# A change to a kernel

A Trainium2 kernel in raw Bass. Each change is traced through the code before it is run; then its result is given, and at the end why.

## The inputs

From the reference program:

~~~python
kernel_name = 'mk_adaln_ffn_d4_seqx_r4_3e25c4'
~~~

The reference program's inputs, by name, type and shape:

~~~text
x: float32 [4, 512, 256]
cond_8: float32 [4, 8]
L0_cond_W_up: float32 [8, 512, 256]
L0_cond_b_up: float32 [8, 512]
L0_cond_W_gate: float32 [8, 512, 256]
L0_cond_b_gate: float32 [8, 512]
L0_cond_W_down: float32 [8, 256, 512]
L0_cond_b_down: float32 [8, 256]
L0_ffn_sim_matrix: float32 [256, 16]
L0_ffn_gates: float32 [16]
L0_ffn_q_proj: float32 [16, 256, 64]
L0_ffn_k_proj: float32 [16, 256, 64]
L0_ffn_v_proj: float32 [16, 256, 64]
L0_ffn_o_proj: float32 [16, 64, 256]
L1_cond_weight: float32 [8, 256, 256]
L1_cond_mask: float32 [256, 256]
L1_cond_bias: float32 [256]
L1_ffn_router_W: float32 [256, 15]
L1_ffn_router_b: float32 [15]
L1_ffn_sW1: float32 [256, 256]
L1_ffn_sb1: float32 [256]
L1_ffn_sW2: float32 [256, 256]
L1_ffn_sb2: float32 [256]
L1_ffn_eW1: float32 [15, 256, 256]
L1_ffn_eb1: float32 [15, 256]
L1_ffn_eW2: float32 [15, 256, 256]
L1_ffn_eb2: float32 [15, 256]
L2_cond_W_base: float32 [256, 256]
L2_cond_b_base: float32 [256]
L2_cond_As: float32 [8, 16, 256]
L2_cond_Bs: float32 [8, 256, 16]
L2_ffn_w_router: float32 [256]
L2_ffn_W1: float32 [256, 1024]
L2_ffn_b1: float32 [1024]
L2_ffn_W2: float32 [1024, 256]
L2_ffn_b2: float32 [256]
L3_cond_skill_gate: float32 [8, 256, 1024]
L3_cond_skill_up: float32 [8, 256, 1024]
L3_cond_skill_down: float32 [8, 1024, 256]
L3_cond_shared_gate: float32 [256, 1024]
L3_cond_shared_up: float32 [256, 1024]
L3_cond_shared_down: float32 [1024, 256]
L3_ffn_gamma1: float32 [256]
L3_ffn_Wq: float32 [256, 256]
L3_ffn_bq: float32 [256]
L3_ffn_Wdown: float32 [256, 64]
L3_ffn_bdown: float32 [64]
L3_ffn_Wup: float32 [64, 512]
L3_ffn_bup: float32 [512]
L3_ffn_Wo: float32 [256, 256]
L3_ffn_bo: float32 [256]
L3_ffn_gamma2: float32 [256]
L3_ffn_Wg: float32 [256, 8]
L3_ffn_bg: float32 [8]
L3_ffn_We: float32 [8, 256, 256]
~~~

## The kernel

This version passes the check below. Parts that the changes do not touch are left out, as marked.

~~~python
from contextlib import ExitStack
import numpy as np
import concourse.bass as bass
from concourse import mybir
ALU = mybir.AluOpType
ACT = mybir.ActivationFunctionType
AX = mybir.AxisListType
F32 = mybir.dt.float32
F32R = mybir.dt.float32r
U32 = mybir.dt.uint32
P = 128
BATCH, T, D = 4, 512, 256
KD = D // P
NT = T // P
# ... lines 15 to 18 left out
QKV = 3 * HD0
# ... lines 20 to 25 left out
HEADS, HD3, L3LAT, E3 = 16, 16, 64, 8
HQ = HEADS // 4
EPS3 = 1e-6
CW, CWE = 1536, 1024
RAW_SLOTS, RAW1_SLOTS, W_SLOTS, W3_SLOTS = 2, 4, 4, 3
PREP_COND, PREP_STEPS = 10, 29
PRIME = 2
# ... lines 33 to 39 left out
CHUNKS = C_L2 + L2_CHUNKS
WIDTHS = ([1024] * 6 + [1536] * 4 + [1024] * 3) * PAIRS + [1024] * TILES1 + [CW2] * L2_CHUNKS
ACT_SPLIT = [C_PAIR * it + c for it in range(PAIRS) for c in range(C_L0C + 2, C_QKV + 2)] + [
    *range(C_L1, CHUNKS)]
Y_LAG = 5
ZERO_SP = 8
TILES3, HID3 = 24, 3
CHUNKS3 = TILES3 // 2
# ... lines 48 to 54 stand in the diff
    c = {6: 0, 9: 1, 14: 2, 17: 3}.get(i)
    return None if b < 2 or c is None else 2 + 4 * (b - 2) + c
class Signal:
    def __init__(self, sem, per_pair, step=1, prime=0):
        self.sem, self.per_pair, self.step, self.prime = sem, per_pair, step, prime
# ... lines 60 to 62 left out
def build(nc, A):
    with ExitStack() as ctx:
        def sb(name, shape, dt=F32):
            return ctx.enter_context(nc.sbuf_tensor(name, shape, dt))
        def sig(name, per_pair, step=1, prime=0):
            return Signal(ctx.enter_context(nc.semaphore(name)), per_pair, step, prime)
# ... lines 69 to 72 left out
        def B(u, i):
            return bank[4 * u + i]
        U = range(2)
        xT = [sb(f"xT{b}", [P, KD, T]) for b in range(BATCH)]
        x_hi = [sb(f"x_hi{u}", [P, KD, T], F32R) for u in U]
        x_lo = [sb(f"x_lo{u}", [P, KD, T], F32R) for u in U]
        h_hi = [sb(f"h_hi{u}", [P, KD, T], F32R) for u in U]
        h_lo = [sb(f"h_lo{u}", [P, KD, T], F32R) for u in U]
        hid_hi = [sb(f"hid_hi{u}", [P, 4, T], F32R) for u in U]
        hid_lo = [sb(f"hid_lo{u}", [P, 4, T], F32R) for u in U]
        F = [sb(f"F{u}", [P, 2, T]) for u in U]
        acc = [sb(f"acc{u}", [P, NT, D]) for u in U]
        G = [sb(f"G{u}", [P, 4 * T]) for u in U]
        base = [sb(f"base{u}", [P, KD, T]) for u in U]
        VW = sb("VW", [P, 2, NT * HEADS * 32])
        raw = [sb(f"raw{i}", [P, CW]) for i in range(RAW_SLOTS)]
        w_hi = [sb(f"w_hi{i}", [P, CW], F32R) for i in range(W3_SLOTS)]
        w_lo = [sb(f"w_lo{i}", [P, CW], F32R) for i in range(W3_SLOTS)]
# ... lines 91 to 95 left out
        K = sb("K", [P, 2176])
        mask1, causal, before = K[:, 0:KD * D], K[:, 512:512 + T], K[:, 1024:1024 + 384 + T]
        b2rows = K[0:E1, 1920:1920 + D]
        raw_s = K[:, 0:CWE]
        ident = sb("ident", [P, P])
        ones = sb("ones", [P, P])
        vecs = sb("vecs", [P, A["vecs"].shape[1]])
        rows = sb("rows", [P, A["rows"].shape[1]])
        NS = A["small"].shape[1]
        small = base[0][:, 0, 0:NS]
        sm_hi = sb("sm_hi", [P, NS], F32R)
        sm_lo = sb("sm_lo", [P, NS], F32R)
        def s2(name, shape, dt=F32):
            return [sb(f"{name}{u}", shape, dt) for u in U]
        lg, pe_, mk, fb, rw = (s2(n, [P, NT, 16]) for n in ("lg", "pexp", "mk", "fb", "rw"))
# ... lines 111 to 113 left out
        st = s2("st", [P, 8, NT])
# ... lines 115 to 131 left out
        V, R, S = A["VEC"], A["ROW"], A["SMALL"]
        def vec(name, m):
            return vecs[:, V[name] + m:V[name] + m + 1]
        def row(name, n):
            return rows[:, R[name]:R[name] + n]
        def small_at(t, name, k, n):
            return t[:, S[name] + k * n:S[name] + (k + 1) * n]
# ... lines 139 to 147 left out
        out_written = sig("out_written", 1, 16)
        l1w_in = sig("l1w_in", 0, 16)
        raw_in = [sig(f"raw_in{i}", 0, 16) for i in range(RAW1_SLOTS)]
        w_hi_ready = sig("w_hi_ready", 0)
        w_hi_act = sig("w_hi_act", 0)
        w_ready = sig("w_ready", 0, prime=PRIME)
# ... lines 154 to 187 left out
        s_in, s_hi, s_ready = (sig("s_in", 0, 16), sig("s_hi", 0), sig("s_ready", 0))
        d3_step = sig("d3_step", TILES3)
        lat_pad = sig("lat_pad", 0)
        base_ready = sig("base_ready", 2)
        ss1, nrm1, rs1, nrm2, rs2 = (sig(n, 1) for n in ("ss1", "nrm1", "rs1", "nrm2", "rs2"))
        rsbc_ready, n3_hi, n3_h = (sig(n, 1) for n in ("rsbc_ready", "n3_hi", "n3_h"))
        n3_F = sig("n3_F", 2)
        q3_ready, q3_sb = (sig(n, 2) for n in ("q3_ready", "q3_sb"))
# ... lines 196 to 201 stand in the diff
        l1_logits, sc_ready = sig_then("l1_logits", 2, "sc_ready", 1)
        l1_exp_in, sc_sb = sig_then("l1_exp_in", 2, "sc_sb", 1)
        l1_exp, sel_ready = sig_then("l1_exp", 2, "sel_ready", 1)
        l1_mask, sig_exp = sig_then("l1_mask", 2, "sig_exp", 1)
# ... lines 206 to 217 left out
        l0_h_hi, kv3_sb = sig_then("l0_h_hi", 4, "kv3_sb", 4)
        l0_sq, sq1 = sig_then("l0_sq", 4, "sq1", 2)
        l0_h, sq2 = sig_then("l0_h", 4, "sq2", 2)
        l0_logits, l3_logits = sig_then("l0_logits", 2, "l3_logits", 1)
        l0_exp_in, l3_exp_in = sig_then("l0_exp_in", 2, "l3_exp_in", 1)
        l0_exp, l3_exp = sig_then("l0_exp", 2, "l3_exp", 1)
        l0_norm, l3_gate = sig_then("l0_norm", 2, "l3_gate", 1)
        l0_rw, base_x = sig_then("l0_rw", 2, "base_x", 1)
        qkv_ready, we_ready = sig_then("qkv_ready", 64, "we_ready", 16)
        qkv_half, we_half = sig_then("qkv_half", 64, "we_half", 16)
        qkv_done, we_done = sig_then("qkv_done", 64, "we_done", 16)
        s0_ready, prod_dve = sig_then("s0_ready", 8, "prod_dve", 16)
        s0_masked, sum_dve = sig_then("s0_masked", 8, "sum_dve", 16)
        s0_max, prod_pool = sig_then("s0_max", 8, "prod_pool", 16)
        s0_p, sum_pool = sig_then("s0_p", 8, "sum_pool", 16)
        mixed, att3_in = sig_then("mixed", 16, "att3_in", 1)
        mixT_ready, o3T_ready = sig_then("mixT_ready", 16, "o3T_ready", 2)
        mix_hi, o3_hi = sig_then("mix_hi", 16, "o3_hi", 2)
        mix_lo, o3_lo = sig_then("mix_lo", 16, "o3_lo", 2)
        s0_pT, att3_exp = sig_then("s0_pT", 8, "att3_exp", 1)
        s0_pT_sb, att3 = sig_then("s0_pT_sb", 8, "att3", 1)
        o0_ready, wo_ready = sig_then("o0_ready", 8, "wo_ready", 2)
        att0, x1_ready = sig_then("att0", 8, "x1_ready", 2)
# ... lines 241 to 258 left out
        prod3 = [quarter3(G[0][:, 1024 * j:1024 * j + 1024]) for j in U]
        prod3_pool = [quarter3(VW[:, 1, 1024 * j:1024 * j + 1024]) for j in U]
        lat_p = [hid_hi[0][:, HID3, :], hid_lo[0][:, HID3, :]]
        l3_hi = hid_hi[1][:].rearrange("p k n -> p (k n)")
        l3_lo = hid_lo[1][:].rearrange("p k n -> p (k n)")
        def special(s):
# ... lines 265 to 273 stand in the diff
        ysb = [F[i % 2][:, i // 2, :] for i in range(4)]
        vrows = VW[:].rearrange("p a (r d) -> p (a r) d", d=D)
        def grow(u, t, j):
            r = TOP1 * t + j
            return vrows[:, r, :] if u == 0 else vrows[:, 12 + r, :] if r < 4 else acc[r // 4 - 1][:, r % 4, :]
        raw1 = [raw[0][:], raw[1][:], VW[:, 0, 0:CW], VW[:, 1, 0:CW]]
        raw1_turns = (TILES1 + RAW1_SLOTS - RAW_SLOTS) // RAW1_SLOTS
        def raw_turn(g):
            if g < C_L1:
                return g // RAW_SLOTS + 1
            return C_L1 // RAW_SLOTS + raw1_turns + (g - C_L1 - TILES1) // RAW_SLOTS + 1
# ... lines 285 to 296 left out
        def tok(t):
            return slice(t * P, (t + 1) * P)
        def mm3(out, sh, sl, mh, ml, first, last, begin=False):
            i = nc.tensor.matmul(out, sh, mh, start=first, stop=False)
            if begin:
                i.then_inc(w_begun.sem, 1)
            nc.tensor.matmul(out, sh, ml, start=False, stop=False)
# ... lines 304 to 309 stand in the diff
            hs, shape = slice(HQ * quarter, HQ * quarter + HQ), [P, HQ, 16, 16]
            if phase == "scores":
                a = q3[w][:, t, hs, :].unsqueeze(2).broadcast_to(shape)
                b = kv3[:, t, 0:D].rearrange("p (g d) -> p g d", d=HD3).unsqueeze(1).broadcast_to(shape)
# ... lines 314 to 319 left out
        def _(sp):
# ... lines 321 to 381 left out
            def dense(n, b):
                if n % CHUNKS3 == 0:
                    for j in U:
                        top3[j] = sp.value_load(cidx[0:1, b:b + 1, j:j + 1], min_val=0, max_val=COND - 1)
                j, c = EXPERTS3[n % CHUNKS3 // 4], n % 4
                sp.wait_ge(*w_ready(0, CHUNKS + n + 1 - RAW_SLOTS))
# ... lines 388 to 397 stand in the diff
            dense(1, 0)
            load_special(0)
            dense(2, 0)
            for b in range(BATCH + 2):
                for i in range(TILES3):
                    n = CHUNKS3 * b + (i + 5) // 2
                    if i % 2 == 1 and n < CHUNKS3 * BATCH:
                        dense(n, n // CHUNKS3)
# ... lines 406 to 415 stand in the diff
            pool.sem_inc(w_ready.sem, PRIME)
            pool.tensor_copy(sm_hi[:], small).then_inc(prep_pool.sem, 1)
            pool.wait_ge(prep_pool.sem, 1)
            pool.tensor_tensor(sm_lo[:], small, sm_hi[:].bitcast(F32), ALU.subtract).then_inc(prep_pool.sem, 1)
            hi_made = [0]
            def split(g):
                s, n = g % W_SLOTS, A["widths"][g]
                if g in ACT_SPLIT:
                    pool.wait_ge(*w_hi_act(0, ACT_SPLIT.index(g) + 1))
                    pool.wait_ge(*w_ready(0, g))
# ... lines 426 to 467 left out
            def dense_lo(n):
                pool.wait_ge(*d3_hi(0, n + 1))
                pool.sem_inc(passed.sem, 1)
                nc.gpsimd.tensor_tensor(w_lo[n % W3_SLOTS][:], raw[n % 2][:], w_hi[n % W3_SLOTS][:].bitcast(F32),
                                        ALU.subtract).then_inc(w_ready.sem, 1)
# ... lines 473 to 479 stand in the diff
                                        ALU.subtract).then_inc(x3_lo.sem, 1)
            def half_sweep(q, h):
                phase, t, k = half3(h)
                if phase == "scores":
                    pool.wait_ge(*q3_sb(q, t // 2 + 1))
                    pool.wait_ge(*kv3_sb(q, t + 1))
                else:
                    pool.wait_ge(*att3(q, 1))
                if h >= 2:
                    pool.wait_ge(*sum_pool(q, h - 1))
                elif q >= 1:
                    pool.wait_ge(*sum_pool(q - 1, 15 + h))
                product3(nc.gpsimd, prod3_pool[h % 2], 2 + k, q % 2, phase, t).then_inc(prod_pool.sem, 1)
            x_lo3(0)
# ... lines 494 to 500 stand in the diff
                    if i % 2 == 0 and 2 <= n < CHUNKS3 * BATCH:
                        dense_lo(n)
                    for h in range(16):
                        if HALF_SLOT[h] == i and 0 <= q < BATCH:
                            half_sweep(q, h)
                        if HALF_SLOT[h] == i + TILES3 and 0 <= p < BATCH:
                            half_sweep(p, h)
                    if special_at(b, i) is not None:
                        special_lo(special_at(b, i))
                    if i == 6 and 1 <= b < BATCH - 1:
                        x_lo3(b + 1)
                    if i == 15 and p >= 0:
                        pool.wait_ge(*g2_h(p, 2))
# ... lines 514 to 519 stand in the diff
            pe.sem_inc(w_begun.sem, PRIME)
            pe.wait_ge(prep.sem, PREP_COND + 1)
            for k in range(KD):
                mm = nc.tensor.matmul(bank[0][:, 0:E0], ones[:], simn[:, k, :], start=k == 0, stop=k == KD - 1)
            mm.then_inc(prep_pe.sem, 1)
            pe.wait_ge(prep.sem, PREP_STEPS)
            def weights(g):
                pe.wait_ge(*w_ready(0, g + 1))
                return w_hi[g % W_SLOTS], w_lo[g % W_SLOTS]
            for it in range(PAIRS):
                g0 = C_PAIR * it
                for cc in range(2):
                    for u in U:
                        if cc == 0:
                            pe.wait_ge(*x_pair(it, u + 1))
                        wh, wl = weights(g0 + C_L0C + 2 * cc + u)
# ... lines 536 to 545 left out
                for u in U:
                    wh, wl = weights(g0 + C_L0C + 4 + u)
# ... lines 548 to 565 left out
                for g in range(8):
                    wh, wl = weights(g0 + C_QKV + g // 2)
# ... lines 568 to 829 left out
            def l3_up(b, i):
                g, ml = TILES3 * b + i, i % 2
                n = g // 2
                pe.wait_ge(*w_ready(0, CHUNKS + n + 1))
                if i == 0:
                    pe.wait_ge(*x3_lo(b, 1))
                wh, wl = w_hi[n % W3_SLOTS], w_lo[n % W3_SLOTS]
                for kind, ready, free in ((0, g3_ready, g3_gelu), (1, u3_ready, g3_hid)):
                    if g >= 2:
                        pe.wait_ge(*free(0, g - 1))
                    else:
                        pe.wait_ge(*wbc_sb(2 + ml, 1))
                    for k in range(KD):
                        cols = slice(512 * kind + D * k + P * ml, 512 * kind + D * k + P * ml + P)
                        mm = mm3(PB[ml][kind][:], wh[:, cols], wl[:, cols], x_hi[b % 2][:, k, :], x_lo[b % 2][:, k, :],
                                 k == 0, k == KD - 1)
                    mm.then_inc(ready.sem, 1)
            def l3_down(g):
                b, i, ml, n = g // TILES3, g % TILES3, g % 2, g // 2
                wh, wl = w_hi[n % W3_SLOTS], w_lo[n % W3_SLOTS]
                pe.wait_ge(*g3_hid(0, g + 1))
                if i == 0 and b < 2:
                    pe.wait_ge(*x2_done(2 + b, 1))
                elif i == 0 and b == 2:
                    pe.wait_ge(*kv3_sb(0, 4))
                elif i == 0:
                    pe.wait_ge(*x_final(b - 3, 2))
                for m in range(KD):
                    cols = slice(1024 + D * ml + P * m, 1024 + D * ml + P * m + P)
                    mm = mm3(B(b % 2, 2 + m)[:], wh[:, cols], wl[:, cols], hid_hi[0][:, g % HID3, :],
                             hid_lo[0][:, g % HID3, :], i == 0, i == TILES3 - 1)
                mm.then_inc(d3_step.sem, 1)
# ... lines 862 to 867 left out
            def queries(w, tp, dst):
                for t in (2 * tp, 2 * tp + 1):
                    for k in range(KD):
                        cols = slice(D * k, D * k + D)
                        mm = mm3(dst[:, D * (t % 2):D * (t % 2) + D], h_hi[w][:, k, tok(t)], h_lo[w][:, k, tok(t)],
                                 l3_hi[:, cols], l3_lo[:, cols], k == 0, k == KD - 1)
                mm.then_inc(q3_ready.sem, 1)
            def keys_values(t, dst):
                cols = slice(640, 640 + 2 * D)
                mm3(dst[:], lat_p[0][:, tok(t)], lat_p[1][:, tok(t)], l3_hi[:, cols], l3_lo[:, cols],
                    True, True).then_inc(kv3_ready.sem, 1)
# ... lines 879 to 915 left out
            def finish3(p, i, x, y):
# ... lines 917 to 953 left out
            def experts3(p, j, dst):
                w, c, t = p % 2, j // 4, j % 4
                _, wh, wl = special(2 + c)
                if t == 0:
                    pe.wait_ge(*s_ready(0, 2 + 4 * p + c + 1))
                if j == 0 and p < BATCH - 1:
                    pe.wait_ge(*kv3_sb(p + 1, 4))
                elif j == 1:
                    pe.wait_ge(*l3_exp_in(p, 1))
                elif j >= 2:
                    pe.wait_ge(*we_done(p, j - 1))
                for k in range(KD):
                    cols = slice(512 * k, 512 * k + 512)
# ... lines 967 to 985 stand in the diff
                              (before, "before"), (mask1, "mask1")):
                act.dma_start(dst, A[name]).then_inc(const_in.sem, 16)
            act.wait_ge(const_in.sem, 16 * 9)
            act.wait_ge(prep.sem, PREP_COND)
            nc.scalar.activation(cexp[:], cexp[:], ACT.Exp).then_inc(prep_act.sem, 1)
            nc.scalar.activation(sg[:], row("gates", E0), ACT.Exp, scale=-1.0).then_inc(prep_act.sem, 1)
            act.wait_ge(prep_pe.sem, 1)
            nc.scalar.activation(cs, bank[0][:, 0:E0], ACT.Sqrt).then_inc(prep_act.sem, 1)
            for b in range(BATCH):
                act.dma_start(xT[b][:], A["x"][b]).then_inc(x_in[b].sem, 16)
            nc.scalar.activation(zeros, mask1, ACT.Copy, scale=0.0).then_inc(zeros_made.sem, 1)
# ... lines 997 to 1132 left out
            for b in range(BATCH):
                u = b % 2
                for m in range(8):
# ... lines 1136 to 1159 left out
                    if m == 5:
                        act.wait_ge(*sel_ready(b, 1))
                        nc.scalar.activation(st[u][:, 6, :], st[u][:, 3, :], ACT.Exp,
                                             scale=-1.0).then_inc(sig_exp.sem, 1)
                act.wait_ge(*wbc_ready(b, 1))
                nc.scalar.activation(G[u][:, T:2 * T], B(u, 0)[:], ACT.Copy).then_inc(wbc_sb.sem, 1)
            def dense_hi(n):
                act.wait_ge(*raw_in[n % 2](0, raw_turn(CHUNKS + n)))
                if n < W3_SLOTS:
                    act.wait_ge(*f2_down(BATCH - 1, 2 * n + 2))
                else:
                    act.wait_ge(*d3_step(0, 2 * (n + 1 - W3_SLOTS)))
                nc.scalar.activation(w_hi[n % W3_SLOTS][:], raw[n % 2][:], ACT.Copy).then_inc(d3_hi.sem, 1)
            def special_hi(s):
                n, hi, _ = special(s)
                p, c = (s - 2) // 4, (s - 2) % 4
# ... lines 1176 to 1186 stand in the diff
                act.wait_ge(*kv3_ready(q, t + 1))
                nc.scalar.activation(kv3[:, t, :], src[:], ACT.Copy).then_inc(kv3_sb.sem, 1)
            def attention3_before(q, i, x, y):
                w = q % 2
                if i == 2:
                    act.wait_ge(*d3_step(q, TILES3))
                    if q >= 2:
                        act.wait_ge(*out_written(0, q - 1))
                    for m in range(KD):
                        nc.scalar.activation(F[w][:, m, :], (x, y)[m][:], ACT.Square).then_inc(sq1.sem, 1)
# ... lines 1197 to 1212 left out
            def attention3_after(q, i):
                w = q % 2
                if i == 4:
                    act.wait_ge(*n3_F(q, 2))
                    nc.scalar.activation(h_hi[w][:], F[w][:], ACT.Copy).then_inc(n3_hi.sem, 1)
                if i == 19:
                    act.wait_ge(*att3_in(q, 1))
                    nc.scalar.activation(att3_p[w], att3_p[w], ACT.Exp,
                                         scale=float(HD3) ** -0.5).then_inc(att3_exp.sem, 1)
            def finish3_before(p, i, x, y):
                w = p % 2
                if i == 5:
                    for m in range(KD):
                        act.wait_ge(*o3T_ready(p, m + 1))
                        nc.scalar.activation(h_hi[w][:, m, :], (x, y)[m][:], ACT.Copy).then_inc(o3_hi.sem, 1)
                if i == 11:
                    act.wait_ge(*l3_logits(p, 1))
                    root(st[w][:, 1, :], y[:, 0:NT]).then_inc(nrm2.sem, 1)
            def finish3_after(p, i):
                w = p % 2
                if i == 7:
                    act.wait_ge(*x1_ready(p, 2))
                    for m in range(KD):
                        nc.scalar.activation(h_hi[w][:, m, :], base[w][:, m, :], ACT.Identity,
                                             scale=vec("gamma2", m)).then_inc(g2_hi.sem, 1)
                    for m in range(KD):
                        nc.scalar.activation(F[w][:, m, :], base[w][:, m, :], ACT.Square).then_inc(sq2.sem, 1)
# ... lines 1240 to 1246 stand in the diff
                    g, n = TILES3 * b + i, CHUNKS3 * b + i // 2 + 1
                    if 0 <= q < BATCH:
                        attention3_before(q, i, x, y)
                    if 0 <= p < BATCH:
                        finish3_before(p, i, x, y)
# ... lines 1252 to 1254 left out
                    if b < BATCH:
# ... lines 1256 to 1262 left out
                        if g >= HID3:
                            act.wait_ge(*d3_step(0, g + 1 - HID3))
                        elif g == 0:
                            act.wait_ge(*f2_down(BATCH - 2, 8))
                        nc.scalar.activation(hid_hi[0][:, g % HID3, :], PB[g % 2][1][:], ACT.Copy).then_inc(g3_hi.sem, 1)
                    if next_chunk and b > 0:
                        dense_hi(n)
                    if 0 <= q < BATCH:
                        attention3_after(q, i)
                    if 0 <= p < BATCH:
                        finish3_after(p, i)
                    if special_at(b, i) is not None:
# ... lines 1275 to 1280 stand in the diff
            done = [0]
            def prepare(ins):
                done[0] += 1
                ins.then_inc(prep.sem, 1)
                dve.wait_ge(prep.sem, done[0])
# ... lines 1286 to 1313 left out
            at = slice(S["sim"], S["sim"] + KD * E0)
# ... lines 1315 to 1319 left out
            for it in range(PAIRS):
# ... lines 1321 to 1591 left out
                for u in U:
                    dve.wait_ge(*sh_out(it, u + 1))
                    for m in range(KD):
                        ins = v.tensor_tensor(xT[2 * it + u][:, m, :], xT[2 * it + u][:, m, :], B(u, m)[:], ALU.add)
# ... lines 1596 to 1647 left out
            def add_experts(b):
                dve.wait_ge(*accT_ready(b, 1))
                for m in range(KD):
                    ins = v.tensor_tensor(xT[b][:, m, :], xT[b][:, m, :], B(b % 2, 2 + m)[:], ALU.add)
# ... lines 1652 to 1696 left out
            def add_ffn(b):
# ... lines 1698 to 1701 left out
                for m in range(KD):
                    step(v.scalar_tensor_tensor(F[u][:, m, :], B(u, 2 + m)[:], vec("b2", m), G[u][:, T:2 * T],
                                                ALU.add, ALU.mult))
                    ins = v.tensor_tensor(xT[b][:, m, :], xT[b][:, m, :], F[u][:, m, :], ALU.add)
# ... lines 1706 to 1748 left out
            def step3(ins):
                steps3[0] += 1
                ins.then_inc(dve3_step.sem, 1)
                dve.wait_ge(dve3_step.sem, steps3[0])
# ... lines 1753 to 1768 left out
            def product(q, h):
                phase, t, k = half3(h)
                if phase == "scores":
                    dve.wait_ge(*q3_sb(q, t // 2 + 1))
                    dve.wait_ge(*kv3_sb(q, t + 1))
                elif h == 8:
                    dve.wait_ge(*att3(q, 1))
                if h >= 2:
                    dve.wait_ge(*sum_dve(q, h - 1))
                elif q >= 1:
                    dve.wait_ge(*sum_dve(q - 1, 15 + h))
                product3(v, prod3[h % 2], k, q % 2, phase, t).then_inc(prod_dve.sem, 1)
# ... lines 1781 to 1784 left out
            def sum_own(q, h):
                dve.wait_ge(*prod_dve(q, h + 1))
                sum3(q, h, prod3[h % 2], h % 2).then_inc(sum_dve.sem, 1)
            def sum_of_pool(q, h):
                dve.wait_ge(*prod_pool(q, h + 1))
                sum3(q, h, prod3_pool[h % 2], 2 + h % 2).then_inc(sum_pool.sem, 1)
            def heads3(col):
                return col.unsqueeze(3).broadcast_to([P, NT, HEADS, HEADS])
            def softmax3_in(q):
                w = q % 2
                dve.wait_ge(*sum_dve(q, 8))
                dve.wait_ge(*sum_pool(q, 8))
                step3(v.tensor_reduce(lg[w][:], att3_p[w], AX.X, ALU.max))
                v.tensor_tensor(att3_p[w], att3_p[w], heads3(lg[w][:]), ALU.subtract).then_inc(att3_in.sem, 1)
            def softmax3(q):
                w = q % 2
                dve.wait_ge(*att3_exp(q, 1))
                step3(v.tensor_reduce(pe_[w][:], att3_p[w], AX.X, ALU.add))
                step3(v.reciprocal(mk[w][:], pe_[w][:]))
                v.tensor_tensor(att3_p[w], att3_p[w], heads3(mk[w][:]), ALU.mult).then_inc(att3.sem, 1)
# ... lines 1805 to 1842 left out
                step3(v.tensor_tensor(lgu, lgu, row("bg", E3).unsqueeze(1).broadcast_to([P, NT, E3]), ALU.add))
# ... lines 1844 to 1856 left out
            def finish3_first(p, i, x, y):
# ... lines 1858 to 1868 left out
                        v.scalar_tensor_tensor(base[w][:, m, :], (x, y)[m][:], vec("bo", m), base[w][:, m, :],
                                               ALU.add, ALU.add).then_inc(x1_ready.sem, 1)
# ... lines 1871 to 1883 left out
            def finish3_second(p, i, x, y):
                w = p % 2
                if i == 8:
                    for m in range(KD):
                        dve.wait_ge(*g2_hi(p, m + 1))
                        v.scalar_tensor_tensor(h_lo[w][:, m, :], base[w][:, m, :], vec("gamma2", m),
                                               h_hi[w][:, m, :].bitcast(F32), ALU.mult,
                                               ALU.subtract).then_inc(g2_h.sem, 1)
                for j in range(16):
                    if max(WE_SLOT[j], 12) == i:
                        experts3(p, j, (x, y)[j % 2])
            def experts3(p, j, src):
                w, c, t = p % 2, j // 4, j % 4
                out = acc[w][:, t, :]
                dve.wait_ge(*we_ready(p, j + 1))
                if c == 0:
                    v.tensor_scalar(out, src[:, 0:D], rw[w][:, t, 0:1], None, ALU.mult).then_inc(we_half.sem, 1)
                else:
                    dve.wait_ge(*we_done(p, j - 3))
                    v.scalar_tensor_tensor(out, src[:, 0:D], rw[w][:, t, 2 * c:2 * c + 1], out, ALU.mult,
                                           ALU.add).then_inc(we_half.sem, 1)
# ... lines 1905 to 1911 stand in the diff
                    if b < BATCH:
                        gated(b, i)
                    if 0 <= p < BATCH:
                        finish3_first(p, i, x, y)
# ... lines 1916 to 1924 left out
                    for h in range(16):
                        r = q if HALF_SLOT[h] == i else p if HALF_SLOT[h] == i + TILES3 else -1
                        if 0 <= r < BATCH:
                            sum_own(r, h)
                            if h % 8 > 0:
                                sum_of_pool(r, h - 1)
                    if 0 <= q < BATCH:
# ... lines 1932 to 1937 stand in the diff
        return w.reshape(-1, P, w.shape[-1]).transpose(1, 0, 2)
    def side(*parts):
        return np.concatenate([p.reshape(p.shape[0], -1) for p in parts], axis=1)
    def percol(v):
# ... lines 1942 to 2005 left out
        at = np.cumsum([0] + [p.shape[1] for _, p in parts]).tolist()
# ... lines 2007 to 2017 left out
    A = {n: nc.dram_tensor(f"in_{n}", a.shape, F32, kind="ExternalInput").ap() for n, a in arrays.items()}
    A["out"] = nc.dram_tensor("out_x", (BATCH, P, KD, T), F32, kind="ExternalOutput").ap()
    for n, m in (("xs", ROWS1), ("ys", TILES1 * SLOTS1)):
        A[n] = nc.dram_tensor(n, (m, D), F32, kind="Internal").ap()
# ... lines 2022 to 2028 left out
~~~

## The check

Each version is built for the chip and then run in the instruction-level simulator with its race detector on. The run must end, and the outputs must be finite and agree with the reference within bounds. A version can fail by a data race, a semaphore race, a deadlock, NaN or inf, wrong values, a read of memory that it has not written, or a refusal by the build. The simulator fills memory that was never written with NaN and refuses most reads of bytes that still belong to an earlier tile. The race detector takes semaphore waits and drains, with what follows from them, as order. Queue order serves between TensorE's matmuls and transposes, except in the row-tile case below; on another engine it does not order a compute instruction's write after an earlier compute instruction's read, whatever the distance. It also counts as data races, when nothing orders them, two engines on one PSUM bank and 32-partition quadrant, reads included; two matmuls from different row tiles of one tiling mode into one bank and quadrant; and two Pool instructions in which different Q7 cores both read or both write the same 16 partitions, the cores being counted from each operand's start partition. A wait on an engine's compute instruction covers its earlier compute instructions. Most reads of SBUF or PSUM bytes last written under another tensor's name are refused, padding included.

## Change 1, to the kernel above

~~~diff
--- before.py
+++ after.py
@@ -48,7 +48,7 @@
 EXPERTS3 = (2, 0, 1)
 HALF_SLOT = [*range(10, 18), *range(20, 28)]
 WE_SLOT = [11, 12, 12, 13, 13, 14, 14, 15, 16, 16, 17, 18, 18, 19, 20, 20]
-SPECIALS = 2 + 4 * BATCH
+SPECIALS = 2 + 4 * (BATCH - 1)
 def special_at(b, i):
     if b == 0:
         return {4: 0, 9: 1}.get(i)
@@ -196,6 +196,7 @@
         lat_ready, lat_hi, lat_lo = (sig(n, 1) for n in ("lat_ready", "lat_hi", "lat_lo"))
         g2_hi, g2_h = (sig(n, 2) for n in ("g2_hi", "g2_h"))
         acc3T_ready, x_final = (sig("acc3T_ready", 2), sig("x_final", 2))
+        we_summed = sig("we_summed", 0)
         l1c_ready, l2c_ready = sig_then("l1c_ready", 4, "l2c_ready", 2)
         l1c_hi, l2c_hi = sig_then("l1c_hi", 4, "l2c_hi", 2)
         l1c_h, l2c_h = sig_then("l1c_h", 4, "l2c_h", 2)
@@ -265,9 +266,15 @@
             if s < 2:
                 at = slice(0, 640) if s == 0 else slice(640, 640 + 1024)
                 return (640, 1024)[s], l3_hi[:, at], l3_lo[:, at]
+            if s >= SPECIALS - 2:
+                i = s - (SPECIALS - 2)
+                return CWE, w_hi[i][:, 0:CWE], w_lo[i][:, 0:CWE]
             if s % 2 == 0:
                 return CWE, w_last[:, 0:CWE], w_last[:, CWE:2 * CWE]
             return CWE, we_hi[:], w_last[:, 2 * CWE:3 * CWE]
+        raw_special = [SPECIALS - 3, SPECIALS - 2]
+        def special_raw(s):
+            return raw[raw_special.index(s)] if s in raw_special else raw_s
         hrow = [G[u][:, 0:NT * D].rearrange("p (t d) -> p t d", t=NT) for u in U]
         earlier = base[1][:, 1, 384:512]
         xt = [base[i % 2][:, i // 2, :].rearrange("p (s d) -> p s d", s=2) for i in range(4)]
@@ -304,6 +311,16 @@
             return nc.tensor.matmul(out, sl, mh, start=False, stop=last)
         PB = [(B(0, 0), B(0, 1)), (B(1, 0), B(1, 1))]
         gelu3 = [G[1][:, 512 * i:512 * i + T] for i in U]
+        LQ, LP = BATCH - 1, BATCH - 2
+        WQ = LQ % 2
+        mlp_x, mlp_y, att_x, att_y = B(1, 2), B(1, 3), B(0, 2), B(0, 3)
+        sum_bank = [B(0, 0), B(0, 1)]
+        scaled = [G[1][:, 512 * i:512 * i + 2 * D] for i in U]
+        out_bank = [B(1, 0), B(1, 1)]
+        we_bank = [mlp_y, att_x, att_y, mlp_x]
+        halves = [slice(0, 2 * P), slice(2 * P, 4 * P)]
+        def of_half(a):
+            return a.rearrange("p (m n) -> p m n", m=KD)
         def half3(h):
             return ("scores", "values")[h // 8], h % 8 // 2, h % 2
         def product3(eng, dst, quarter, w, phase, t):
@@ -388,10 +405,16 @@
                 sp.dma_start(raw[n % 2][:], A["shared"][c] if j == 2 else A["skill"][bass.ds(top3[j], 1), c]
                              ).then_inc(raw_in[n % 2].sem, 16)
             def load_special(s):
-                if s > 0:
+                n, to = special(s)[0], raw_s
+                if s in raw_special:
+                    g = CHUNKS + CHUNKS3 * BATCH - 2 + raw_special.index(s)
+                    sp.wait_ge(*w_ready(0, g + 1))
+                    to = raw[g % 2]
+                elif s == SPECIALS - 1:
+                    sp.wait_ge(*s_ready(0, s - 2))
+                elif s > 0:
                     sp.wait_ge(*s_ready(0, s))
-                n = special(s)[0]
-                sp.dma_start(raw_s[:, 0:n], A["l3q"] if s == 0 else A["l3ko"] if s == 1 else A["l3e"][(s - 2) % 4]
+                sp.dma_start(to[:, 0:n], A["l3q"] if s == 0 else A["l3ko"] if s == 1 else A["l3e"][(s - 2) % 4]
                              ).then_inc(s_in.sem, 16)
             top3 = [None, None]
             dense(0, 0)
@@ -406,10 +429,13 @@
                     s = special_at(b, i)
                     if s is not None and s + 1 < SPECIALS:
                         load_special(s + 1)
-                    if b >= 2 and i == TILES3 - 1:
+                    if 2 <= b < BATCH + 1 and i == TILES3 - 1:
                         sp.wait_ge(*x_final(b - 2, 2))
                         sp.dma_start(A["out"][b - 2], base[b % 2][:]).then_inc(out_written.sem, 16)
-            sp.wait_ge(*out_written(0, BATCH))
+            for c in U:
+                sp.wait_ge(*x_final(LQ, c + 1))
+                sp.dma_start(A["out"][LQ][:, :, halves[c]], base[WQ][:, :, halves[c]]).then_inc(out_written.sem, 16)
+            sp.wait_ge(*out_written(0, BATCH + 1))
         @block.gpsimd
         def _(pool):
             pool.wait_ge(const_in.sem, 16 * 9)
@@ -473,7 +499,7 @@
             def special_lo(s):
                 n, hi, lo = special(s)
                 pool.wait_ge(*s_hi(0, s + 1))
-                nc.gpsimd.tensor_tensor(lo, raw_s[:, 0:n], hi.bitcast(F32), ALU.subtract).then_inc(s_ready.sem, 1)
+                nc.gpsimd.tensor_tensor(lo, special_raw(s)[:, 0:n], hi.bitcast(F32), ALU.subtract).then_inc(s_ready.sem, 1)
             def x_lo3(b):
                 pool.wait_ge(*x3_hi(b, 1))
                 nc.gpsimd.tensor_tensor(x_lo[b % 2][:], xT[b][:], x_hi[b % 2][:].bitcast(F32),
@@ -494,7 +520,7 @@
             dense_lo(0)
             x_lo3(1)
             dense_lo(1)
-            for b in range(BATCH + 2):
+            for b in range(BATCH):
                 q, p = b - 1, b - 2
                 for i in range(TILES3):
                     n = CHUNKS3 * b + i // 2 + 1
@@ -514,6 +540,26 @@
                         pool.wait_ge(*sq2(p, 2))
                         nc.gpsimd.tensor_tensor(base[p % 2][:], base[p % 2][:], xT[p][:],
                                                 ALU.add).then_inc(base_x.sem, 1)
+            for h in range(12, 16):
+                half_sweep(LP, h)
+            special_lo(10)
+            special_lo(11)
+            special_lo(12)
+            for h in range(2):
+                half_sweep(LQ, h)
+            special_lo(13)
+            for h in range(2, 8):
+                half_sweep(LQ, h)
+            pool.wait_ge(*g2_h(LP, 2))
+            pool.wait_ge(*sq2(LP, 2))
+            nc.gpsimd.tensor_tensor(base[LP % 2][:], base[LP % 2][:], xT[LP][:], ALU.add).then_inc(base_x.sem, 1)
+            for h in range(8, 16):
+                half_sweep(LQ, h)
+            for c in U:
+                pool.wait_ge(*g2_h(LQ, 2 * c + 2))
+                pool.wait_ge(*sq2(LQ, c + 1))
+                nc.gpsimd.tensor_tensor(base[WQ][:, :, halves[c]], base[WQ][:, :, halves[c]], xT[LQ][:, :, halves[c]],
+                                        ALU.add).then_inc(base_x.sem, 1)
         @block.tensor
         def _(pe):
             pe.wait_ge(const_in.sem, 16 * 9)
@@ -967,19 +1013,129 @@
                     mm = mm3(dst[:], h_hi[w][:, k, tok(t)], h_lo[w][:, k, tok(t)], wh[:, cols], wl[:, cols],
                              k == 0, k == KD - 1)
                 mm.then_inc(we_ready.sem, 1)
-            for b in range(BATCH + 2):
+            for b in range(BATCH):
                 q, p = b - 1, b - 2
                 x, y = B((b - 1) % 2, 2), B((b - 1) % 2, 3)
                 for i in range(TILES3):
                     g = TILES3 * b + i
-                    if b < BATCH:
-                        l3_up(b, i)
-                    if 2 <= g < TILES3 * BATCH + 2:
+                    l3_up(b, i)
+                    if g >= 2:
                         l3_down(g - 2)
-                    if 0 <= q < BATCH:
+                    if 0 <= q:
                         attention3(q, i, x, y)
-                    if 0 <= p < BATCH:
+                    if 0 <= p:
                         finish3(p, i, x, y)
+            def last_experts(p, n, c, t, dst):
+                _, wh, wl = special(2 + 4 * LP + c)
+                pe.wait_ge(*s_ready(0, 2 + 4 * LP + c + 1))
+                for k in range(KD):
+                    cols = slice(512 * k, 512 * k + 512)
+                    mm = mm3(dst[:], h_hi[p % 2][:, k, tok(t)], h_lo[p % 2][:, k, tok(t)], wh[:, cols], wl[:, cols],
+                             k == 0, k == KD - 1)
+                mm.then_inc(we_ready.sem, 1)
+            def experts_lp(*js):
+                for j in js:
+                    pe.wait_ge(*(we_done(LP, j - 3) if j >= 4 else kv3_sb(LQ, 4)))
+                    last_experts(LP, j, j % 4, j // 4, we_bank[j % 4])
+                    if j >= 2:
+                        sum_lp(j - 2)
+            def sum_lp(j):
+                t, c = j // 4, j % 4
+                pe.wait_ge(*we_done(LP, j + 1))
+                for e in U:
+                    for m in range(KD):
+                        mm = nc.tensor.matmul(sum_bank[m][:, tok(t)], scaled[j % 2][:, D * e + P * m:D * e + P * m + P],
+                                              ident[:], start=c == 0 and e == 0, stop=c == 3 and e == 1)
+                mm.then_inc(we_summed.sem, 1)
+            def experts_lq(c, *js):
+                for j in js:
+                    n = 8 * c + j
+                    pe.wait_ge(*(we_done(LQ, n - 3) if n >= 4 else x_final(LP, 2) if n >= 2 else we_done(LP, 16)))
+                    last_experts(LQ, n, j // 2, 2 * c + j % 2, we_bank[(n + 2) % 4])
+            def heads_half(c):
+                pe.wait_ge(*l3_exp_in(LP, 1))
+                pe.wait_ge(*sum_dve(LQ, 12 + 4 * c))
+                pe.wait_ge(*sum_pool(LQ, 12 + 4 * c))
+                for m in range(KD):
+                    for j in U:
+                        mm = nc.tensor.transpose(out_bank[c][:, 2 * P * m + P * j:2 * P * m + P * j + P],
+                                                 acc[WQ][:, 2 * c + j, P * m:P * m + P], ident[:])
+                mm.then_inc(o3T_ready.sem, 1)
+            def wo_half(c):
+                pe.wait_ge(*o3_lo(LQ, c + 1))
+                for m in range(KD):
+                    for k in range(KD):
+                        cols = slice(1152 + D * k + P * m, 1152 + D * k + P * m + P)
+                        mm = mm3(out_bank[c][:, 2 * P * m:2 * P * m + 2 * P], l3_hi[:, cols], l3_lo[:, cols],
+                                 h_hi[WQ][:, k, halves[c]], h_lo[WQ][:, k, halves[c]], k == 0, k == KD - 1)
+                mm.then_inc(wo_ready.sem, 1)
+            def gate_half(c):
+                pe.wait_ge(*sq2(LQ, c + 1))
+                pe.wait_ge(*x1_ready(LQ, 2 * c + 2))
+                for j in U:
+                    for k in range(KD):
+                        nc.tensor.matmul(out_bank[c][:, j:j + 1], F[LP % 2][:, k, tok(2 * c + j)], ones[:, 0:1],
+                                         start=k == 0, stop=k == KD - 1)
+                pe.wait_ge(*g2_h(LQ, 2 * c + 2))
+                for j in U:
+                    for k in range(KD):
+                        at = tok(2 * c + j)
+                        mm = mm3(out_bank[c][:, 64 + E3 * j:64 + E3 * j + E3], h_hi[WQ][:, k, at], h_lo[WQ][:, k, at],
+                                 small_at(sm_hi, "wg", k, E3), small_at(sm_lo, "wg", k, E3), k == 0, k == KD - 1)
+                mm.then_inc(l3_logits.sem, 1)
+            def sums_transposed(c):
+                pe.wait_ge(*we_done(LQ, 8 * c + 8))
+                pe.wait_ge(*l3_exp_in(LQ, c + 1))
+                for m in range(KD):
+                    for j in U:
+                        mm = nc.tensor.transpose(out_bank[c][:, 2 * P * m + P * j:2 * P * m + P * j + P],
+                                                 acc[WQ][:, 2 * c + j, P * m:P * m + P], ident[:])
+                mm.then_inc(acc3T_ready.sem, 1)
+            l3_down(TILES3 * BATCH - 2)
+            l3_down(TILES3 * BATCH - 1)
+            attention3(LQ, 2, att_x, att_y)
+            attention3(LQ, 3, att_x, att_y)
+            pe.wait_ge(*n3_h(LQ, 1))
+            for k in range(KD):
+                cols = slice(512 + L3LAT * k, 512 + L3LAT * k + L3LAT)
+                mm = mm3(att_x[0:L3LAT, :], l3_hi[:, cols], l3_lo[:, cols], h_hi[WQ][:, k, :], h_lo[WQ][:, k, :],
+                         k == 0, k == KD - 1)
+            mm.then_inc(lat_ready.sem, 1)
+            queries(WQ, 0, att_y)
+            queries(WQ, 1, mlp_x)
+            pe.wait_ge(*lat_lo(LQ, 1))
+            keys_values(0, mlp_y)
+            keys_values(1, att_x)
+            pe.wait_ge(*q3_sb(LQ, 1))
+            keys_values(2, att_y)
+            pe.wait_ge(*q3_sb(LQ, 2))
+            keys_values(3, mlp_x)
+            pe.wait_ge(*sum_dve(LP, 16))
+            pe.wait_ge(*sum_pool(LP, 16))
+            for m in range(KD):
+                for t in range(NT):
+                    mm = nc.tensor.transpose(out_bank[m][:, tok(t)], acc[LP % 2][:, t, P * m:P * m + P], ident[:])
+                mm.then_inc(o3T_ready.sem, 1)
+            finish3(LP, 6, *out_bank)
+            finish3(LP, 10, *out_bank)
+            experts_lp(*range(13))
+            heads_half(0)
+            wo_half(0)
+            experts_lp(13, 14, 15)
+            sum_lp(14)
+            sum_lp(15)
+            for m in range(KD):
+                pe.sem_inc(acc3T_ready.sem, 1)
+            gate_half(0)
+            experts_lq(0, 0, 1, 2, 3)
+            heads_half(1)
+            wo_half(1)
+            experts_lq(0, 4, 5, 6, 7)
+            gate_half(1)
+            experts_lq(1, 0, 1, 2, 3)
+            sums_transposed(0)
+            experts_lq(1, 4, 5, 6, 7)
+            sums_transposed(1)
         @block.scalar
         def _(act):
             for dst, name in ((small, "small"), (cond_er[:], "cond_er"), (b2rows, "b2rows"), (causal, "causal"),
@@ -1176,11 +1332,13 @@
                 act.wait_ge(*s_in(0, s + 1))
                 if s < 4:
                     act.wait_ge(*f2_down(BATCH - 1, 8))
+                elif s >= SPECIALS - 2:
+                    act.wait_ge(*d3_step(0, TILES3 * BATCH))
                 elif c < 2:
                     act.wait_ge(*we_ready(p - 1, 4 * c + 12))
                 else:
                     act.wait_ge(*we_ready(p, 4 * c - 4))
-                nc.scalar.activation(hi, raw_s[:, 0:n], ACT.Copy).then_inc(s_hi.sem, 1)
+                nc.scalar.activation(hi, special_raw(s)[:, 0:n], ACT.Copy).then_inc(s_hi.sem, 1)
             def root(dst, src):
                 return nc.scalar.activation(dst, src, ACT.Sqrt, scale=1.0 / D, bias=vec("eps", 0))
             def keys_values_out(q, t, src):
@@ -1240,7 +1398,7 @@
                 if i == 11:
                     act.wait_ge(*l3_exp_in(p, 1))
                     nc.scalar.activation(pe_[w][:, :, 0:E3], lg[w][:, :, 0:E3], ACT.Exp).then_inc(l3_exp.sem, 1)
-            for b in range(BATCH + 2):
+            for b in range(BATCH):
                 q, p = b - 1, b - 2
                 x, y = B((b - 1) % 2, 2), B((b - 1) % 2, 3)
                 for i in range(TILES3):
@@ -1275,6 +1433,63 @@
                         special_hi(special_at(b, i))
                     if i == 5 and 1 <= b < BATCH - 1:
                         nc.scalar.activation(x_hi[(b + 1) % 2][:], xT[b + 1][:], ACT.Copy).then_inc(x3_hi.sem, 1)
+            def scale_lp(*js):
+                for j in js:
+                    t, c = j // 4, j % 4
+                    act.wait_ge(*we_ready(LP, j + 1))
+                    act.wait_ge(*l3_gate(LP, 1))
+                    if j >= 2:
+                        act.wait_ge(*we_summed(0, j - 1))
+                    for e, done in ((0, we_half), (1, we_done)):
+                        nc.scalar.activation(scaled[j % 2][:, D * e:D * e + D], we_bank[j % 4][:, D * e:D * e + D], ACT.Copy,
+                                             scale=rw[LP % 2][:, t, 2 * c + e:2 * c + e + 1]).then_inc(done.sem, 1)
+            def heads_rounded(c):
+                act.wait_ge(*o3T_ready(LQ, c + 1))
+                nc.scalar.activation(h_hi[WQ][:, :, halves[c]], of_half(out_bank[c][:]), ACT.Copy).then_inc(o3_hi.sem, 1)
+            def norm_rounded(c):
+                act.wait_ge(*x1_ready(LQ, 2 * c + 2))
+                for m in range(KD):
+                    nc.scalar.activation(h_hi[WQ][:, m, halves[c]], base[WQ][:, m, halves[c]], ACT.Identity,
+                                         scale=vec("gamma2", m)).then_inc(g2_hi.sem, 1)
+                nc.scalar.activation(F[LP % 2][:, :, halves[c]], base[WQ][:, :, halves[c]], ACT.Square
+                                     ).then_inc(sq2.sem, 1)
+            def gate_roots(c):
+                act.wait_ge(*l3_logits(LQ, c + 1))
+                root(st[WQ][:, 1, 2 * c:2 * c + 2], out_bank[c][:, 0:2]).then_inc(nrm2.sem, 1)
+            def gate_exps(c):
+                act.wait_ge(*l3_exp_in(LQ, c + 1))
+                nc.scalar.activation(pe_[WQ][:, 2 * c:2 * c + 2, 0:E3], lg[WQ][:, 2 * c:2 * c + 2, 0:E3],
+                                     ACT.Exp).then_inc(l3_exp.sem, 1)
+            attention3_before(LQ, 2, mlp_x, mlp_y)
+            attention3_before(LQ, 3, att_x, att_y)
+            special_hi(10)
+            attention3_after(LQ, 4)
+            special_hi(11)
+            special_hi(12)
+            attention3_before(LQ, 8, att_x, att_y)
+            act.wait_ge(*prod_dve(LP, 16))
+            act.wait_ge(*prod_pool(LP, 16))
+            keys_values_out(LQ, 0, mlp_y)
+            keys_values_out(LQ, 1, att_x)
+            keys_values_out(LQ, 2, att_y)
+            keys_values_out(LQ, 3, mlp_x)
+            finish3_before(LP, 5, *out_bank)
+            finish3_after(LP, 7)
+            special_hi(13)
+            finish3_before(LP, 11, *out_bank)
+            finish3_after(LP, 11)
+            scale_lp(*range(5))
+            attention3_after(LQ, 19)
+            scale_lp(*range(5, 13))
+            heads_rounded(0)
+            scale_lp(13, 14, 15)
+            norm_rounded(0)
+            gate_roots(0)
+            gate_exps(0)
+            heads_rounded(1)
+            norm_rounded(1)
+            gate_roots(1)
+            gate_exps(1)
         @block.vector
         def _(dve):
             v = nc.vector
@@ -1905,7 +2120,7 @@
                 dve.wait_ge(*we_half(p, j + 1))
                 v.scalar_tensor_tensor(out, src[:, D:2 * D], rw[w][:, t, 2 * c + 1:2 * c + 2], out, ALU.mult,
                                        ALU.add).then_inc(we_done.sem, 1)
-            for b in range(BATCH + 2):
+            for b in range(BATCH):
                 q, p = b - 1, b - 2
                 x, y = B((b - 1) % 2, 2), B((b - 1) % 2, 3)
                 for i in range(TILES3):
@@ -1932,6 +2147,135 @@
                         attention3_second(q, i)
                     if 0 <= p < BATCH:
                         finish3_second(p, i, x, y)
+            def sweep(q, h):
+                product(q, h)
+                sum_own(q, h)
+            def experts_lq(c, *js):
+                for j in js:
+                    n, e, t = 8 * c + j, j // 2, 2 * c + j % 2
+                    src, out = we_bank[(n + 2) % 4], acc[WQ][:, t, :]
+                    dve.wait_ge(*we_ready(LQ, n + 1))
+                    if e == 0:
+                        v.tensor_scalar(out, src[:, 0:D], rw[WQ][:, t, 0:1], None, ALU.mult).then_inc(we_half.sem, 1)
+                    else:
+                        dve.wait_ge(*we_done(LQ, n - 1))
+                        v.scalar_tensor_tensor(out, src[:, 0:D], rw[WQ][:, t, 2 * e:2 * e + 1], out, ALU.mult,
+                                               ALU.add).then_inc(we_half.sem, 1)
+                    dve.wait_ge(*we_half(LQ, n + 1))
+                    v.scalar_tensor_tensor(out, src[:, D:2 * D], rw[WQ][:, t, 2 * e + 1:2 * e + 2], out, ALU.mult,
+                                           ALU.add).then_inc(we_done.sem, 1)
+            def heads_residue(c):
+                dve.wait_ge(*o3_hi(LQ, c + 1))
+                v.tensor_tensor(h_lo[WQ][:, :, halves[c]], of_half(out_bank[c][:]), h_hi[WQ][:, :, halves[c]].bitcast(F32),
+                                ALU.subtract).then_inc(o3_lo.sem, 1)
+            def x1_half(c):
+                dve.wait_ge(*wo_ready(LQ, c + 1))
+                for m in range(KD):
+                    v.scalar_tensor_tensor(base[WQ][:, m, halves[c]], out_bank[c][:, 2 * P * m:2 * P * m + 2 * P],
+                                           vec("bo", m), base[WQ][:, m, halves[c]], ALU.add,
+                                           ALU.add).then_inc(x1_ready.sem, 1)
+            def norm_residue(c):
+                for m in range(KD):
+                    dve.wait_ge(*g2_hi(LQ, 2 * c + m + 1))
+                    v.scalar_tensor_tensor(h_lo[WQ][:, m, halves[c]], base[WQ][:, m, halves[c]], vec("gamma2", m),
+                                           h_hi[WQ][:, m, halves[c]].bitcast(F32), ALU.mult,
+                                           ALU.subtract).then_inc(g2_h.sem, 1)
+            def gate_in_half(c):
+                at, n = slice(2 * c, 2 * c + 2), [P, 2, E3]
+                lgu = lg[WQ][:, at, 0:E3]
+                dve.wait_ge(*nrm2(LQ, c + 1))
+                step3(v.reciprocal(st[WQ][:, 2, at], st[WQ][:, 1, at]))
+                step3(v.tensor_tensor(lgu, out_bank[c][:, 64:64 + 2 * E3].rearrange("p (t e) -> p t e", t=2),
+                                      st[WQ][:, 2, at].unsqueeze(2).broadcast_to(n), ALU.mult))
+                step3(v.tensor_tensor(lgu, lgu, row("bg", E3).unsqueeze(1).broadcast_to(n), ALU.add))
+                step3(v.tensor_reduce(st[WQ][:, 0, at], lgu, AX.X, ALU.max))
+                v.tensor_tensor(lgu, lgu, st[WQ][:, 0, at].unsqueeze(2).broadcast_to(n),
+                                ALU.subtract).then_inc(l3_exp_in.sem, 1)
+            def gate_half(c):
+                at = slice(2 * c, 2 * c + 2)
+                pu = pe_[WQ][:, at, 0:E3]
+                dve.wait_ge(*l3_exp(LQ, c + 1))
+                step3(v.tensor_reduce(st[WQ][:, 3, at], pu, AX.X, ALU.add))
+                step3(v.reciprocal(st[WQ][:, 4, at], st[WQ][:, 3, at]))
+                step3(v.tensor_tensor(st[WQ][:, 4, at], st[WQ][:, 4, at], st[WQ][:, 2, at], ALU.mult))
+                v.tensor_tensor(rw[WQ][:, at, 0:E3], pu, st[WQ][:, 4, at].unsqueeze(2).broadcast_to([P, 2, E3]),
+                                ALU.mult).then_inc(l3_gate.sem, 1)
+                dve.wait_ge(*l3_gate(LQ, c + 1))
+            def final_half(c):
+                dve.wait_ge(*base_x(LQ, c + 1))
+                dve.wait_ge(*acc3T_ready(LQ, c + 1))
+                v.tensor_tensor(base[WQ][:, :, halves[c]], base[WQ][:, :, halves[c]], of_half(out_bank[c][:]),
+                                ALU.add).then_inc(x_final.sem, 1)
+            sweep(LP, 12)
+            sum_of_pool(LP, 11)
+            sweep(LP, 13)
+            attention3_first(LQ, 3, att_x, att_y)
+            sum_of_pool(LP, 12)
+            sweep(LP, 14)
+            attention3_first(LQ, 4, att_x, att_y)
+            sum_of_pool(LP, 13)
+            product(LP, 15)
+            attention3_first(LQ, 5, att_x, att_y)
+            sum_own(LP, 15)
+            sum_of_pool(LP, 14)
+            sum_of_pool(LP, 15)
+            attention3_first(LQ, 8, att_x, att_y)
+            attention3_first(LQ, 9, mlp_x, mlp_y)
+            sweep(LQ, 0)
+            finish3_first(LP, 6, *out_bank)
+            sweep(LQ, 1)
+            sum_of_pool(LQ, 0)
+            finish3_first(LP, 7, *out_bank)
+            sweep(LQ, 2)
+            sum_of_pool(LQ, 1)
+            finish3_second(LP, 8, *out_bank)
+            sweep(LQ, 3)
+            sum_of_pool(LQ, 2)
+            sweep(LQ, 4)
+            sum_of_pool(LQ, 3)
+            finish3_first(LP, 11, *out_bank)
+            sweep(LQ, 5)
+            sum_of_pool(LQ, 4)
+            finish3_first(LP, 12, *out_bank)
+            sweep(LQ, 6)
+            sum_of_pool(LQ, 5)
+            sweep(LQ, 7)
+            sum_of_pool(LQ, 6)
+            sum_of_pool(LQ, 7)
+            softmax3_in(LQ)
+            softmax3(LQ)
+            sweep(LQ, 8)
+            for h in range(9, 12):
+                sweep(LQ, h)
+                sum_of_pool(LQ, h - 1)
+            sum_of_pool(LQ, 11)
+            sweep(LQ, 12)
+            heads_residue(0)
+            sweep(LQ, 13)
+            sum_of_pool(LQ, 12)
+            x1_half(0)
+            sweep(LQ, 14)
+            sum_of_pool(LQ, 13)
+            norm_residue(0)
+            sweep(LQ, 15)
+            sum_of_pool(LQ, 14)
+            finish3_first(LP, 23, *sum_bank)
+            sum_of_pool(LQ, 15)
+            gate_in_half(0)
+            gate_half(0)
+            experts_lq(0, 0, 1)
+            heads_residue(1)
+            experts_lq(0, 2, 3)
+            x1_half(1)
+            experts_lq(0, 4, 5)
+            norm_residue(1)
+            experts_lq(0, 6, 7)
+            gate_in_half(1)
+            gate_half(1)
+            experts_lq(1, 0, 1, 2, 3)
+            final_half(0)
+            experts_lq(1, 4, 5, 6, 7)
+            final_half(1)
 def layouts(i):
     f = {}
     def cols(w):
~~~

### Trace

1. Hunks in order.
 - SPECIALS becomes 14.
 - `we_summed` is new.
 - `special` puts s=12, 13 in `w_hi[0..1]`/`w_lo[0..1]`; `special_raw` puts s=11, 12 in `raw[0]`, `raw[1]`.
 - Constants: LQ=3, LP=2, WQ=1, and bank names.
 - SP: `load_special` has new waits and targets; the last output goes out in halves.
 - Pool: the loop is cut to b<4, then a tail.
 - PE: loop cut and a tail, with `sum_bank`, `out_bank`, `we_bank` and `pe.sem_inc(acc3T_ready.sem, 1)`.
 - ACT: a wait for s>=12, loop cut, tail.
 - DVE: loop cut, tail.

2. Do the special indices still agree? The SP loop remains `range(BATCH + 2)`. b=3 gives s=6..9 and loads 7..10; b=4 gives s=10..13 and loads 11, 12, 13; at s=13, 14 < 14 is false; b=5 loads nothing. ACT and Pool take 10..13 in their tails. The numbers are consistent.

3. Are the raw buffers the same on both sides? s=11 waits `w_ready` for dense chunk 46 and goes to `raw[g % 2]`; `special_raw` reads `raw[0]`. The two agree if CHUNKS is even; the lines defining its terms are left out. The wait covers `dense_lo(46)`, the last reader of that slot, and that in turn follows `dense_hi(46)` through `d3_hi`. s=13 returns to `raw_s` after `s_ready(0, 11)`, which is the end of `special_lo(10)`. The bytes are safe.

4. Does `s_in` still name which load has landed? Before, every load s>0 waited `s_ready(0, s)`, so special s-1 had been loaded, rounded and subtracted before load s was issued: one DMA in flight. Now load 10 waits `s_ready(0, 10)`. Load 11 waits only `w_ready(0, CHUNKS+47)`, and load 12 `w_ready(0, CHUNKS+48)`. All increment `s_in` by 16. ACT's `special_hi(10)` does `act.wait_ge(*s_in(0, 11))`, that is 176.

5. Values by hand: loads 0..9 give 160, known complete through `s_ready` 10. Loads 10, 11, 12 can then bring the value to 208. The 176 can be reached by load 11's sixteen increments, or a mix with load 10's. Is there an order by some other path? Between load 10 (SP b=3, i=17) and load 11 (b=4, i=6) SP waits `x_final(1, 2)` for output 1. That is DVE work of p=1 inside b=3. The only consumer that waits for `s_in` 176 is `special_hi(10)`, placed after ACT's b loop and after two `attention3_before(LQ, ...)` calls. `w_ready` for chunks 46 and 47 comes from `dense_lo` at b=3, i=18 and 20, with no `s_in` wait after special 9's. Nothing printed orders load 10's completion before load 11's issue.

6. Can the SP queue itself order them? The Trainium skill's DMA page says completion is not FIFO per issuing engine, and that two in-flight DMAs on one semaphore may fill each other's counts; it asks for one semaphore per in-flight slot. This kernel's `raw_in` list follows that, one semaphore per slot. So the wait at 176 can be met by different increments. The waits for 11 (192) and 12 (208) have the same trouble: load 13 issues after `special_lo(10)`, which does not prove 11 or 12 landed.

7. `w_hi[0]`, `w_hi[1]` for specials 12, 13: `act.wait_ge(*d3_step(0, TILES3 * BATCH))` covers all 96 down steps, so all matmul reads of these slots are over. `special_lo` follows `s_hi`, so `w_lo` is covered as well.

8. Is `scaled` free? It is G[1][:, 0:1024], under `gelu3`. ACT's first write waits `we_ready(LP, 1)`; PE issues that after the last `l3_down`, which waited `g3_hid` 96. Reuse waits `we_summed(0, j-1)`: for j=2 one, that is `sum_lp(0)`. The slot is free.

9. `sum_lp` groups: for t, start at c=0, e=0, stop at c=3, e=1, eight matmuls per m into columns of tok(t). Groups in one bank run one after another, each finished before the next start clears bits. Values stand.

10. PE then does `pe.sem_inc(acc3T_ready.sem, 1)` twice after `sum_lp(15)`, without a wait for `we_summed` 16. DVE's `finish3_first(LP, 23, *sum_bank)` is meant to read `sum_bank` behind that signal; its body is left out. The Trainium skill's PSUM page says an increment on a sequencer instruction is no completion signal for matmuls. The check's rule is that a wait on an engine's compute instruction covers its earlier compute instructions, and a `sem_inc` is not one. The `sem_inc` is a possible second fault, met much later than step 5.

11. Expert banks: `we_bank[j % 4]`, and for j>=4 a wait on `we_done(LP, j-3)`, i.e. index j-4 evacuated. For j<4 `kv3_sb(LQ, 4)` covers the four `keys_values` banks. LQ uses (n+2)%4 with n>=4 behind `we_done(LQ, n-3)`; n=0 waits `we_done(LP, 16)`. Sound.

12. `out_bank[c]` chain: transposes (`l3_exp_in(LP, 1)`), rounding `o3_hi`, residue `o3_lo`, `wo_half`, `x1_ready(LQ, 2c+2)`, gate columns, `l3_exp_in(LQ, c+1)`, sums. Each overwrite sits behind the last reader. acc[1] rows 0..1 are rewritten by `experts_lq(0)` after `heads_residue(0)`, and rows 2..3 by `experts_lq(1)` after `heads_residue(1)`. Those waits close it.

13. Counts: `x_final` gains one per half, `sq2` one per half, `g2_h` and `x1_ready` two per half; LQ is the last batch, so totals match the waits. Final `out_written(0, 5)` = 3 whole DMAs + 2 halves. No cycle is seen: load 13 needs only `special_lo(10)`, and output 2 is issued after load 13.

14. Pool tail: `half_sweep(LP, 12..15)` picks up after h=11 in b=3, since HALF_SLOT[12..15] = 24..27. Base adds wait `g2_h` and `sq2`. Complete.

15. Weighing: the surest fault is `s_in` shared by loads 10, 11 and 12 with no order between them, present on every schedule as an unordered set of increments before `special_hi(10)`'s wait. The bare `sem_inc` of step 10 ranks behind it, being later. The forecast is a semaphore race report, with a pass left possible if the simulator treats one queue's DMA completions as ordered.

Verdict before the run: it fails with a semaphore race (chance of passing: 30 in 100).

### Result

The version failed with a semaphore race.

~~~text
SemaphoreRace: Activation (I-12618) waits for semaphore $189 s_in >= 192, which can be met by SP (I-1937) (incremented it to 192) and also by SP (I-1939) (incremented it to 208): on hardware the wait may pass after either.
~~~

## Trying a fix

Steps 5 and 6 found it: `s_in >= 192` is `special_hi(11)`'s wait, 192 is load 11's increment and 208 load 12's. `load_special` must first wait for all earlier loads, likewise before 11 and 13. Step 10's bare `pe.sem_inc` also does not prove the last `sum_lp` matmuls finished; it needs a wait for `we_summed` 16 or an explicit drain before it.

~~~diff
--- before.py
+++ after.py
@@ -407,4 +407,6 @@
             def load_special(s):
                 n, to = special(s)[0], raw_s
+                if s >= SPECIALS - 3:
+                    sp.wait_ge(*s_in(0, s))
                 if s in raw_special:
                     g = CHUNKS + CHUNKS3 * BATCH - 2 + raw_special.index(s)
@@ -1125,4 +1127,5 @@
             sum_lp(14)
             sum_lp(15)
+            pe.wait_ge(*we_summed(0, 16))
             for m in range(KD):
                 pe.sem_inc(acc3T_ready.sem, 1)
~~~

Loads 11, 12 and 13 are issued only at `s_in` 176, 192 and 208, so each later increment follows those that every ACT wait counts. These waits need only DMAs already issued and add no cycle. `sum_lp` runs sixteen times, so `we_summed` reaches 16 before the two `acc3T_ready` increments. The main risk is a bank or buffer hazard in left-out bodies that the first report hid. Chance of passing: 82 in 100.

The patched version passed the check.

The run confirms that the three `s_in` waits and the `we_summed` wait together pass; the patched version was not run on a chip. The `s_in` waits cure the race. They give up the overlap of loads 10 to 13 with each other, though 11 and 12 keep their buffers in `raw`. "must first wait" is too strong: a semaphore of its own for each load in flight would also serve. No run tested the `we_summed` wait alone.

## Why change 1 failed

The deciding rule comes from the message and the Trainium skill's DMA page: where DMAs in flight share a semaphore, a wait for less than their total can be met by the wrong one's increments. Before the change, `s_ready(0, s)` before every load s > 0 kept one special in flight. A chip could be harmed too: that page reports stale data measured on trn2 from such sharing.

The trace in hindsight. Steps 4 to 6 decided it; step 6 names the reported wait, "The waits for 11 (192) and 12 (208) have the same trouble". Step 15 put the first fault elsewhere, "before `special_hi(10)`'s wait", at 176. No message speaks of 176. The printed code does not make load 11's issue wait for load 10, but step 5 passed over one thing: `attention3_before(LQ, 2, ...)` makes ACT wait for `out_written` of output 1, which SP issues after load 10. A completion increment is a strongly ordered write on its DMA engine, so load 10 may already have landed when ACT reaches the wait at 176. Nothing of the kind is printed for 192.

Step 10's bare `pe.sem_inc(acc3T_ready.sem, 1)` stays in the patched version, now behind a wait for `we_summed` 16. Whether it would have failed alone was not run.

Steps 3 and 10 partly rested on left-out lines: the parity of CHUNKS and the body of `finish3_first`.

To carry over. When a change lets a further DMA be issued before the earlier one is known to have landed, recount every cumulative wait on a semaphore that they share. Unless the waiting engine already knows that what it counts has landed, each increment that such a wait does not count must be ordered after the wait or after the increments that it counts. A semaphore for each transfer in flight, or a wait for the total of all of them, also serves.
